# A change to a kernel

A Trainium2 kernel in Tile for eight cores. Each change is traced through the code before it is run; then its result is given, and at the end why.

## The inputs

From the reference program:

~~~python
kernel_name = 'mk_sandwich_d1_jaxref_r8_130b8c'
~~~

The reference program's inputs, by name, type and shape, before any split over the cores:

~~~text
L0_attn_x: bfloat16 [16, 512, 128]
L0_attn_Wq: bfloat16 [128, 128]
L0_attn_bq: bfloat16 [128]
L0_attn_Wk: bfloat16 [128, 128]
L0_attn_bk: bfloat16 [128]
L0_attn_Wv: bfloat16 [128, 128]
L0_attn_bv: bfloat16 [128]
L0_attn_Wp: bfloat16 [128, 128]
L0_attn_bp: bfloat16 [128]
L0_ffn_gate_w: bfloat16 [128, 16]
L0_ffn_gate_b: bfloat16 [16]
L0_ffn_w1: bfloat16 [16, 128, 176]
L0_ffn_b1: bfloat16 [16, 176]
L0_ffn_w3: bfloat16 [16, 128, 176]
L0_ffn_b3: bfloat16 [16, 176]
L0_ffn_w2: bfloat16 [16, 176, 128]
L0_ffn_b2: bfloat16 [16, 128]
L0_ffn_sw1: bfloat16 [128, 352]
L0_ffn_sb1: bfloat16 [352]
L0_ffn_sw3: bfloat16 [128, 352]
L0_ffn_sb3: bfloat16 [352]
L0_ffn_sw2: bfloat16 [352, 128]
L0_ffn_sb2: bfloat16 [128]
~~~

## The kernel

This version passes the check below.

~~~python
import functools
import math
import numpy as np
import concourse.bass as bass
from concourse import mybir
from concourse.kernels.custom_comms.operand import get_peer_info
from concourse.libnrt import ArmIdentity
dt = mybir.dt
AF = mybir.ActivationFunctionType
ALU = mybir.AluOpType
PSUM = bass.MemoryType.PSUM
BF, F32, F16 = dt.bfloat16, dt.float32, dt.float16
NTOK, C, NH, HS = 1024, 128, 16, 8
B, T, NT, HT = 2, 512, 4, 256
E, INTER, NCH = 16, 176, 22
SH, SHP = 352, 384
EPS = 1e-5
LIMIT = 75.0
def input_shard_spec():
    return {"L0_attn_x": (("core_a", "core_b", "hbm"), None, None)}
def const_table():
    p = np.arange(128)
    t = np.arange(T, dtype=np.float64)
    inv = 1.0 / 10000.0 ** (np.arange(HS // 2) * 2.0 / HS)
    ang = t[None, :] * inv[(p % HS) // 2][:, None]
    kmask = ((p[:, None] // HS) % 4 == np.arange(4)[None, :]).astype(np.float64)
    sel = np.zeros((128, 128))
    for e in range(E):
        sel[e, 8 * e : 8 * e + 8] = 1.0
    iota = np.tile(np.arange(E, dtype=np.float64), (128, 1))
    hind = (p[:, None] // HS == np.arange(NH)[None, :]).astype(np.float64)
    c = np.arange(128)
    hsel = np.zeros((128, 4, 128))
    for q in range(4):
        hsel[(8 * (c // 8) + 2 * q + 64) % 128, q, c] = 1.0
    parts = [np.cos(ang), np.sin(ang), np.eye(128), sel, kmask, iota, hind, hsel.reshape(128, 512)]
    return np.concatenate(parts, axis=1).astype(np.float16)
N_PT, N_S, N_A = 8, 8, 5
BIAS = dict(G=1.4, A=0.3)
LAG = dict(P=0.0, A=0.0, V=0.1, G=0.1)
class Task:
    def __init__(self, fn, alts, deps, acq, rel, prio, at):
        self.fn, self.alts, self.deps, self.acq, self.rel, self.prio, self.at = fn, alts, [d for d in deps if d], acq, rel, prio, at
        self.t1 = self.eng = None
class Plan:
    def __init__(self, **bufs):
        self.tasks, self.bufs = [], bufs
        self.allocs = {k: [] for k in bufs}
        self.owner = {}
    def add(self, eng, us, fn, deps=(), acq=None, rel=(), prio=5, at=0.0, alt=None):
        alts = [(eng, us)] + ([alt] if alt else [])
        t = Task(fn, alts, deps, acq, rel, prio, at)
        self.tasks.append(t)
        return t
    def ready(self, t, eng):
        r = t.at
        for d in t.deps:
            r = max(r, d.t1 + (LAG[eng[0]] if d.eng[-1] == eng[0] else 0.2 if d.eng[0] == "P" else 0.14))
        if t.acq:
            slots = self.allocs[t.acq]
            i = len(slots) - self.bufs[t.acq]
            if i >= 0:
                if slots[i] is None:
                    return None
                r = max(r, slots[i] + 0.14)
        return r
    def run(self):
        free = dict(P=6.0, A=5.4, V=0.9, G=1.8)
        users = {}
        for t in self.tasks:
            t.wait = len(t.deps)
            for d in t.deps:
                users.setdefault(d, []).append(t)
        front = [t for t in self.tasks if not t.wait]
        n = 0
        while front:
            best = None
            for t in front:
                opts = []
                r0 = 0.0
                for eng, us in t.alts:
                    r = self.ready(t, eng)
                    if r is not None:
                        st = max([r] + [free[e] for e in eng])
                        r0 = max(r0, r)
                        opts.append((st + us + (BIAS[t.alts[1][0]] if eng == "V" and len(t.alts) > 1 else 0), st, eng, us))
                if not opts:
                    continue
                _, st, eng, us = min(opts)
                key = st + 0.03 * min(t.prio, 6) - 0.05 * min(st - r0, 8.0)
                if best is None or key < best[0]:
                    best = (key, st, eng, us, t)
            if best is None:
                raise RuntimeError("the plan is stuck")
            _, st, eng, us, t = best
            front.remove(t)
            n += 1
            t.t1, t.eng = st + us, eng
            if eng == "P" and st - free["P"] > 0.3:
                self.fill(int((st - free["P"] - 0.15) / 0.085))
            for e in eng:
                free[e] = t.t1
            if t.acq:
                self.owner[t] = (t.acq, len(self.allocs[t.acq]))
                self.allocs[t.acq].append(None)
            for o in t.rel:
                pool, i = self.owner[o]
                self.allocs[pool][i] = t.t1
            _i0=Plan.nc.next_id()
            t.fn(eng) if len(t.alts) > 1 else t.fn()
            print("\nTK %7.2f %5.2f %s %s %d %d"%(st,us,eng,t.fn.__qualname__.split("<locals>.")[-1]+("@" if t.acq is None else "@"+t.acq),_i0,Plan.nc.next_id()))
            for u in users.get(t, ()):
                u.wait -= 1
                if not u.wait:
                    front.append(u)
        assert n == len(self.tasks)
        return max(free.values())
def kernel(tc, ins, outs):
    nc = tc.nc
    out = outs[0][:, :, :].rearrange("b t c -> (b t) c")
    I = {k[3:]: v for k, v in ins.items()}
    V, G, S, PE, SY = nc.vector, nc.gpsimd, nc.scalar, nc.tensor, nc.sync
    with (
        tc.tile_pool(name="const", bufs=1) as cp,
        tc.tile_pool(name="act", bufs=2) as ap,
        tc.tile_pool(name="small", bufs=8) as sp,
        tc.tile_pool(name="work", bufs=N_A) as wp,
        tc.tile_pool(name="silu", bufs=N_S) as slp,
        tc.tile_pool(name="exact", bufs=1) as xp,
        tc.tile_pool(name="keep", bufs=4) as xp2,
        tc.tile_pool(name="probs", bufs=N_PT) as ptp,
        tc.tile_pool(name="psS", bufs=2, space=PSUM) as psS,
        tc.tile_pool(name="psA", bufs=1, space=PSUM) as psA,
        tc.tile_pool(name="psH", bufs=2, space=PSUM) as psH,
        tc.tile_pool(name="psY", bufs=1, space=PSUM) as psY,
        tc.tile_pool(name="dram", bufs=1, space=bass.MemoryType.DRAM) as dp,
        tc.manual_schedule(
            engines={mybir.EngineType.Activation, mybir.EngineType.PE, mybir.EngineType.DVE, mybir.EngineType.Pool}
        ),
    ):
        zero = cp.tile([128, T], BF, name="zero")
        V.memset(zero[:], 0.0)
        xs = cp.tile([128, B * NT, C], BF, name="xs")
        xin = I["attn_x"][:, :, :].rearrange("b (t p) c -> p (b t) c", p=128)
        SY.dma_start(xs[:, 0:NT, :], xin[:, 0:NT, :])
        tab = const_table()
        ctab = nc.inline_tensor(tab, "ctab")
        cst = cp.tile([128, tab.shape[1]], F16, name="cst")
        wsb = cp.tile([128, 4, C], BF, name="wsb")
        brow = cp.tile([1, 4, C], BF, name="brow")
        wn = ("attn_Wq", "attn_Wk", "attn_Wv", "attn_Wp")
        bn = ("attn_bq", "attn_bk", "attn_bv", "attn_bp")
        for i in (0, 1):
            S.dma_start(brow[:, i, :], I[bn[i]][None, :])
        S.dma_start(cst[:], ctab[:, :])
        SY.dma_start(xs[:, NT:, :], xin[:, NT:, :])
        for i in (1, 0, 2):
            SY.dma_start(wsb[:, i, :], I[wn[i]][:, :])
        SY.dma_start(wsb[:, 3, :], I[wn[3]][:, :])
        for i in (2, 3):
            SY.dma_start(brow[:, i, :], I[bn[i]][None, :])
        o = 2 * T
        cosT, sinT = cst[:, 0:T], cst[:, T:o]
        ident, self_, kmask, iota = cst[:, o : o + 128], cst[0 : E + 1, o + 128 : o + 256], cst[:, o + 256 : o + 260], cst[:, o + 260 : o + 276]
        hind, hsel = cst[:, o + 276 : o + 292], cst[:, o + 292 : o + 804].rearrange("p (q c) -> p q c", q=4)
        xr = cp.tile([128, B, 2, 2, C], BF, name="xr")
        for b in range(B):
            SY.dma_start(xr[:, b, :, :, :], I["attn_x"][b, :, :].rearrange("(f p t) c -> p f t c", f=2, t=2))
        NW = E * INTER
        NF = SHP + NW
        wraw = [cp.tile([128, NF], BF, name=f"wraw{i}") for i in range(2)]
        wrow = [cp.tile([128, NF], BF, name=f"wrow{i}") for i in range(2)]
        graw = cp.tile([128, 2, E], BF, name="graw")
        w2s = cp.tile([128, NCH, C], BF, name="w2s")
        sw2 = cp.tile([128, 3, C], BF, name="sw2")
        SY.dma_start(graw[0:1, 0, :], I["ffn_gate_b"][None, :])
        SY.dma_start(graw[1:, 0, :], I["ffn_gate_w"][1:, :])
        for i in range(2):
            SY.dma_start(wrow[i][0:1, :].rearrange("p (a c) -> p a c", c=400), zero[0:1, 0:400].unsqueeze(1).to_broadcast([1, NF // 400, 400]))
        SY.dma_start(graw[0:1, 1, :], zero[0:1, 0:E])
        SY.dma_start(graw[1:, 1, :], I["ffn_gate_w"][0:1, :].to_broadcast([127, E]))
        for i in range(2):
            n = "13"[i]
            SY.dma_start(wraw[i][0:1, 0:SH], I["ffn_sb" + n][None, :])
            SY.dma_start(wraw[i][1:, 0:SH], I["ffn_sw" + n][1:, :])
            SY.dma_start(wrow[i][1:, 0:SH], I["ffn_sw" + n][0:1, :].to_broadcast([127, SH]))
        for i in range(2):
            n = "13"[i]
            SY.dma_start(wraw[i][0:1, SHP:], I["ffn_b" + n][:, :].rearrange("e h -> (e h)")[None, :])
            SY.dma_start(wraw[i][1:, SHP:].rearrange("d (e h) -> d e h", e=E), I["ffn_w" + n][:, 1:, :].rearrange("e d h -> d e h"))
            SY.dma_start(wrow[i][1:, SHP:].rearrange("d (e h) -> d e h", e=E), I["ffn_w" + n][:, 0:1, :].rearrange("e d h -> d e h").to_broadcast([127, E, INTER]))
        SY.dma_start(sw2[:, 0:2, :], I["ffn_sw2"][0:256, :].rearrange("(c p) d -> p c d", p=128))
        SY.dma_start(sw2[0:96, 2, :], I["ffn_sw2"][256:352, :])
        SY.dma_start(w2s[:], I["ffn_w2"][:, :, :].rearrange("e (r c) d -> (e r) c d", c=NCH))
        b2a = cp.tile([E + 1, C], BF, name="b2a")
        SY.dma_start(b2a[0:E, :], I["ffn_b2"][:, :])
        SY.dma_start(b2a[E : E + 1, :], I["ffn_sb2"][None, :])
        ones = cp.tile([1, T], BF, name="ones")
        V.memset(ones[:], 1.0)
        mhalf = cp.tile([128, NT], F32, name="mhalf")
        V.memset(mhalf[:], -0.5)
        vz = [cp.tile([128, NT, NH, 32], F16, name=f"vz{b}") for b in range(B)]
        G.memset(vz[0][:], 0.0)
        kzs = [cp.tile([128, 4, T], F16, name=f"kz{b}") for b in range(B)]
        ybank = psY.tile([128, 2, 2, C], F32, name="y")
        def keep_warm(n):
            for _ in range(n):
                PE.matmul(abank[:, 320:T], zero[:, 0:128], zero[:, 0 : T - 320], start=False, stop=True, skip_group_check=True)
        wrot = cp.tile([128, 2, C], BF, name="wrot")
        brot = cp.tile([1, 2, C], BF, name="brot")
        for i in (1, 0):
            for dst, src in ((brot[:, i, :], brow[:, i, :]), (wrot[:, i, :], wsb[:, i, :])):
                d2 = dst.rearrange("p (h two) -> p h two", two=2)
                s2 = src.rearrange("p (h two) -> p h two", two=2)
                S.activation(d2[:, :, 0], s2[:, :, 1], AF.Copy, scale=-1.0)
                S.activation(d2[:, :, 1], s2[:, :, 0], AF.Copy)
        abank = psA.tile([128, T], F32, name="av")
        bcp = abank[:, 0:4]
        PE.matmul(abank[:], zero[:, 0:128], zero[:], start=True, stop=True, skip_group_check=True)
        keep_warm(44)
        for i in (1, 0):
            PE.matmul(bcp[:, 2 * i : 2 * i + 1], brow[:, i, :], ones[:, 0:1], start=True, stop=True, skip_group_check=True)
            PE.matmul(bcp[:, 2 * i + 1 : 2 * i + 2], brot[:, i, :], ones[:, 0:1], start=True, stop=True, skip_group_check=True)
        bcol = cp.tile([128, 4], F32, name="bcol")
        base = cp.tile([128, 2], F32, name="base")
        hind32 = cp.tile([128, NH], F32, name="hind32")
        onez = cp.tile([128, 4, 4, 32], F16, name="onez")
        wfold = [cp.tile([128, SHP + NW], F16, name=f"wfold{i}") for i in range(2)]
        gwf = cp.tile([128, E], F16, name="gwf")
        wpc = cp.tile([128, C], F16, name="wpc")
        bpc = cp.tile([1, C], F16, name="bpc")
        def pool_constants():
            G.memset(onez[:], 0.0)
            for i in range(4):
                for q in range(4):
                    G.memset(onez[:, i, q, HS * i + 2 * q : HS * i + 2 * q + 2], 1.0)
            G.memset(base[:], math.exp(1.0 / math.sqrt(HS)))
            for i in range(2):
                G.memset(wraw[i][:, SH:SHP], 0.0)
                G.memset(wrow[i][:, SH:SHP], 0.0)
            G.tensor_copy(hind32[:], hind)
        PIECES = ((0, 0), (0, 1), (1, 1), (1, 0))
        yfin = {p: cp.tile([128, 2, C], BF, name=f"yfin{p[0]}{p[1]}") for p in PIECES}
        recv = {p: dp.tile([8, HT, C], BF, name=f"recv{p[0]}{p[1]}") for p in PIECES}
        def stats(srcs):
            st = sp.tile([128, NT, 6], F32, name="st")
            mv = sp.tile([128, NT, 2], F32, name="mv")
            ve = sp.tile([128, NT], F32, name="ve")
            n = len(srcs)
            for t, s in enumerate(srcs):
                V.bn_stats(st[:, t, :], s)
            for t in range(n):
                V.bn_aggr(mv[:, t, :], st[:, t, :])
            V.tensor_scalar_add(ve[:, 0:n], mv[:, 0:n, 1], EPS)
            return mv, ve, n
        def rstd(mv, ve, n):
            rs = sp.tile([128, NT], F32, name="rs")
            G.tensor_tensor(rs[:, 0:n], ve[:, 0:n], mhalf[:, 0:n], op=ALU.pow)
            return mv, rs
        def normalize(eng, dst, src, mv, rs, t):
            eng.tensor_scalar(dst, src, mv[:, t, 0:1], rs[:, t : t + 1], op0=ALU.subtract, op1=ALU.mult)
        def transposes(srcs):
            pt = psH.tile([128, T], F16, name="h")
            for t, s in enumerate(srcs):
                PE.transpose(pt[:, 128 * t : 128 * t + 128], s, ident)
            return pt[:, 0 : 128 * len(srcs)]
        X2, QK, GUARD, Y, F = {}, {}, {}, {}, {}
        GENG = (mybir.EngineType.SP, mybir.EngineType.DVE, mybir.EngineType.Pool)
        PA, PB, PC, PD = PIECES
        plan = Plan(S=2, H=2, A=1, Y=2, pt=N_PT, s=N_S, a=N_A, a2=N_A)
        add = plan.add
        X, QKT, KZ, VZ = {}, {}, {}, {}
        mode = [None]
        plan.fill = keep_warm
        def load_batch(b, prio, at):
            D = {}
            def f_stats():
                D["st"] = stats([xs[:, NT * b + t, :] for t in range(NT)])
            def f_pow():
                D["st"] = rstd(*D["st"])
            def f_norm():
                D["xn"] = ap.tile([128, NT, C], F16, name="xn")
                for t in range(NT):
                    normalize(V if b == 0 else G, D["xn"][:, t, :], xs[:, NT * b + t, :], *D["st"], t)
            def f_tr():
                D["pt"] = transposes([D["xn"][:, t, :] for t in range(NT)])
            def f_xT():
                D["xT"] = ap.tile([128, T], F16, name="xT")
                if b == 0:
                    S.activation(D["xT"][:], D["pt"], AF.Copy)
                else:
                    V.tensor_copy(D["xT"][:], D["pt"])
            t = add("V", 1.2, f_stats, prio=prio, at=at)
            t = add("G", 1.0, f_pow, [t], prio=prio)
            t = add("V", 0.9, f_norm, [t], prio=prio) if b == 0 else add("G", 3.1, f_norm, [t], prio=prio)
            t = tr = add("P", 0.5, f_tr, [t], acq="H", prio=prio)
            t = xT = add("A", 0.5, f_xT, [t], rel=[tr], prio=prio) if b == 0 else add("V", 0.6, f_xT, [t], rel=[tr], prio=prio)
            rot = {}
            def rotated(i):
                pool = "S" if b == 0 else "H"
                halves = []
                if b == 0:
                    def f_proj():
                        D["p", i] = psS.tile([128, 2, T], F32, name="su")
                        for m in range(2):
                            PE.matmul(D["p", i][:, m, :], (wrot if m else wsb)[:, i, :], D["xT"][:], start=True, stop=True)
                    p = add("P", 0.8, f_proj, [xT], acq="S", prio=prio)
                    for m in range(2):
                        def f_bias(m=m):
                            D["t", i, m] = wp.tile([128, T], F16, name="t1")
                            S.activation(D["t", i, m][:], D["p", i][:, m, :], AF.Identity, bias=bcol[:, 2 * i + m : 2 * i + m + 1])
                        def f_mul(m=m):
                            V.tensor_tensor(D["t", i, m][:], D["t", i, m][:], sinT if m else cosT, op=ALU.mult)
                        a = add("A", 0.6, f_bias, [p, t_bcol], rel=[p] if m else (), prio=prio)
                        halves.append(add("V", 0.35, f_mul, [a], prio=prio))
                else:
                    for m in range(2):
                        def f_proj(m=m):
                            D["p", i, m] = psH.tile([128, T], F32, name="h")
                            PE.matmul(D["p", i, m][:], (wrot if m else wsb)[:, i, :], D["xT"][:], start=True, stop=True)
                        def f_rope(m=m):
                            D["t", i, m] = wp.tile([128, T], F16, name="t1")
                            V.scalar_tensor_tensor(
                                D["t", i, m][:], D["p", i, m][:], bcol[:, 2 * i + m : 2 * i + m + 1], sinT if m else cosT, op0=ALU.add, op1=ALU.mult
                            )
                        p = add("P", 0.25, f_proj, [xT], acq="H", prio=prio)
                        halves.append(add("V", 0.67, f_rope, [p, t_bcol], rel=[p], prio=prio))
                def f_sum():
                    D["r", i] = cp.tile([128, T], F16, name=f"rot{i}{b}")
                    V.tensor_tensor(D["r", i][:], D["t", i, 0][:], D["t", i, 1][:], op=ALU.add)
                rot[i] = add("V", 0.35, f_sum, halves, prio=prio)
            rotated(1)
            rotated(0)
            QKT[b] = rot[0]
            for i in range(4):
                def f_mask(eng, i=i):
                    (V if eng == "V" else G).tensor_scalar_mul(kzs[b][:, i, :], D["r", 1][:], kmask[:, i : i + 1])
                KZ[b, i] = add("V", 0.27, f_mask, [rot[1]], prio=prio + i // 2, alt=("G", 1.2))
            def f_pv():
                D["pv"] = pv = psH.tile([128, NT, C], F32, name="h")
                for t in range(NT):
                    PE.matmul(pv[:, t, :], D["xT"][:, 128 * t : 128 * t + 128], wsb[:, 2, :], start=True, stop=True, skip_group_check=True)
            def f_place():
                v = vz[b][:]
                V.tensor_copy(
                    bass.AP(v.tensor, v.offset, [v.ap[0], [128, 4 * NT], [32 + HS, 4], [1, HS]]),
                    D["pv"][:].rearrange("p t (j i d) -> p (t j) i d", i=4, d=HS),
                )
            p = add("P", 0.4, f_pv, [xT], acq="H", prio=prio + 2)
            VZ[b] = add("V", 0.6, f_place, [p, t_vz1 if b else None], rel=[p], prio=prio + 2)
            QK[b] = D
            def f_max(i):
                if i == 0:
                    D["m"] = sp.tile([128, 2], F32, name="mqk")
                V.tensor_reduce(D["m"][:, i : i + 1], D["r", i][:], mybir.AxisListType.X, ALU.max, apply_absolute_value=True)
            def f_prod():
                D["pr"] = sp.tile([128, 1], F32, name="pr")
                V.tensor_tensor(D["pr"][:], D["m"][:, 0:1], D["m"][:, 1:2], op=ALU.mult)
            def f_bd():
                D["pbd"] = psH.tile([1, NH], F32, name="h")
                PE.matmul(D["pbd"][:], D["pr"][:], hind32[:], start=True, stop=True)
            def f_flag():
                bd = sp.tile([1, 1], F32, name="bd")
                V.reduce_max(bd[:], D["pbd"][:], axis=mybir.AxisListType.X)
                D["fl"] = sp.tile([1, 1], dt.int32, name="flag")
                V.tensor_single_scalar(D["fl"][:], bd[:], LIMIT * math.sqrt(HS), op=ALU.is_le)
            def f_load():
                GUARD[b] = nc.values_load(D["fl"][:], engines=GENG, min_val=0, max_val=1)
            t = add("V", 0.6, lambda: f_max(0), [rot[0]], prio=9)
            t = add("V", 0.6, lambda: f_max(1), [rot[1], t], prio=9)
            t = add("V", 0.07, f_prod, [t], prio=9)
            t = p = add("P", 0.1, f_bd, [t, t_const], acq="H", prio=9)
            t = add("V", 0.3, f_flag, [t], rel=[p], prio=9)
            D["guard"] = add("VG", 0.3, f_load, [t], prio=9)
        WP, WF, WG = [], [], []
        def fold_weights():
            D = {}
            def f_centre(dst, src, n):
                wm = cp.tile([n, 1], F32, name=f"wm{n}")
                V.reduce_sum(wm[:], src, axis=mybir.AxisListType.X)
                V.tensor_scalar_mul(wm[:], wm[:], 1.0 / C)
                V.tensor_scalar(dst[:], src, wm[:], None, op0=ALU.subtract)
            def f_bv():
                D["bv"] = psH.tile([128, 1], F32, name="h")
                PE.matmul(D["bv"][:], brow[:, 2, :], ones[:, 0:1], start=True, stop=True)
            def f_bvc():
                D["bvc"] = cp.tile([128, 1], BF, name="bvc")
                V.tensor_copy(D["bvc"][:], D["bv"][:])
            def f_bvp():
                D["bvp"] = psH.tile([1, C], F32, name="h")
                PE.matmul(D["bvp"][:], D["bvc"][:], wsb[:, 3, :], start=True, stop=True)
            def f_bp():
                bp = cp.tile([1, C], F32, name="bp")
                V.tensor_tensor(bp[:], D["bvp"][:], brow[:, 3, :], op=ALU.add)
                f_centre(bpc, bp[:], 1)
            WP.append(add("V", 0.7, lambda: f_centre(wpc, wsb[:, 3, :], 128), prio=6, at=15.0))
            t = h = add("P", 0.05, f_bv, acq="H", prio=6, at=15.0)
            t = add("V", 0.07, f_bvc, [t], rel=[h], prio=6)
            t = h = add("P", 0.1, f_bvp, [t], acq="H", prio=6)
            WP.append(add("V", 0.9, f_bp, [t], rel=[h], prio=6))
            WG.append(add("V", 0.1, lambda: V.tensor_tensor(gwf[:], graw[:, 0, :], graw[:, 1, :], op=ALU.subtract), prio=8, at=16.0))
            for c0 in [0] + list(range(SHP, NF, INTER * 4)):
                n = SHP if c0 == 0 else INTER * 4
                for i in range(2):
                    def f_fold(eng, c0=c0, n=n, i=i):
                        e = V if eng == "V" else G
                        e.tensor_tensor(wfold[i][:, c0 : c0 + n], wraw[i][:, c0 : c0 + n], wrow[i][:, c0 : c0 + n], op=ALU.subtract)
                    at = 16.0 if c0 == 0 else 22.0 if i == 0 else 27.0
                    WF.append(add("V", 0.07 + n / 1920, f_fold, [t_const], prio=8, at=at, alt=("G", 0.1 + n / 500)))
        last_act, phase = [None], [None]
        F, OUT = {}, {}
        def act_item(us, fn, deps, m, **kw):
            def f():
                mode[0] = m
                fn()
            if m != phase[0]:
                us += 1.3 if phase[0] else 0.0
                phase[0] = m
            last_act[0] = add("A", us, f, list(deps) + [last_act[0]], prio=0, **kw)
            return last_act[0]
        last_s = [None]
        def attend(p):
            b, half = p
            q0 = HT * half
            D = dict(AV=[], started=set(), av=abank)
            F[p] = D
            units = [(kb, ip) for kb in range(2 * half + 1) for ip in range(2)] + [(2 * half + 1, None)]
            for jp in range(2):
                for kb, ip in units:
                    yield one(p, b, half, q0, D, jp, kb, ip, jp == 1 and (kb, ip) == units[-1])
        def one(p, b, half, q0, D, jp, kb, ip, last):
            js = (2 * jp, 2 * jp + 1)
            iis = (2 * ip, 2 * ip + 1) if ip is not None else range(4)
            n = T // len(iis)
            U = {}
            def f_s():
                U["su"] = su = psS.tile([128, 2, T], F32, name="su")
                for x, i in enumerate(iis):
                    for jj, j in enumerate(js):
                        PE.matmul(
                            su[:, jj, n * x : n * x + n],
                            kzs[b][32 * j : 32 * j + 32, i, 128 * kb : 128 * kb + 128],
                            QK[b]["r", 0][32 * j : 32 * j + 32, q0 + HT - n : q0 + HT],
                            start=True,
                            stop=True,
                            skip_group_check=True,
                        )
            def f_e():
                U["pt"] = ptp.tile([128, 2, T], BF, name="pt")
                S.activation(U["pt"][:], U["su"][:], AF.Exp, scale=1.0 / math.sqrt(HS))
            def f_m():
                v = U["pt"][:].rearrange("p j (i q) -> p (j i) q", q=n)[:, :, 0:128]
                m = 2 * len(iis)
                G.affine_select(v, v, pattern=[[0, m], [1, 128]], compare_op=ALU.is_ge, fill=0.0, base=0, channel_multiplier=-1)
            def f_av():
                started = D["started"]
                for x, i in enumerate(iis):
                    for k in range(2):
                        for q in range((HT - n) // 64, 4) if k else (None,):
                            for j in js:
                                col = (j + 2) % 4 if k else j
                                at = slice(32 * col, 32 * col + 32)
                                src = U["pt"][:, j - js[0], n * x : n * x + n]
                                if k:
                                    c0 = 64 * q - (HT - n)
                                    args = D["av"][at, HT : HT + 64], onez[:, i, q, :], src[:, c0 : c0 + 64]
                                else:
                                    args = D["av"][at, HT - n : HT], vz[b][:, kb, 4 * j + i, :], src
                                PE.matmul(*args, start=col not in started, stop=True, tile_position=(0, 32 * col), skip_group_check=True)
                                started.add(col)
                keep_warm(2)
            ts = add("P", 0.31, f_s, [QKT[b], last_s[0]] + [KZ[b, i] for i in iis], acq="S", prio=0)
            last_s[0] = ts
            te = act_item(0.91, f_e, [ts], "exp", acq="pt", rel=[ts])
            tm = te
            if kb >= 2 * half:
                tm = add("G", 0.6 if ip is not None else 1.05, f_m, [te], prio=2)
            tv = add("P", 0.56, f_av, [tm, VZ[b], t_const, D["AV"][-1] if D["AV"] else None], acq=None if D["AV"] else "A", rel=[te], prio=4)
            D["AV"].append(tv)
            if last:
                chain(p, b, half, D)
        def exact(p):
            b, half = p
            qr, kr, yT = QK[b]["r", 0], QK[b]["r", 1], Y[p]
            dq, dk, dv = (dp.tile([C, T], F16, name=f"x{n}{b}{half}") for n in "qkv")
            with tc.If(GUARD[b] == 0):
                SY.dma_start(dq[:], qr[:])
                SY.dma_start(dk[:], kr[:])
                yat = xp.tile([128, 2, C], F16, name="xy")
                for h in range(NH):
                    hs = slice(HS * h, HS * h + HS)
                    for t in range(NT):
                        SY.dma_start(dv[hs, 128 * t : 128 * t + 128].rearrange("d p -> p d"), vz[b][:, t, h, HS * (h % 4) : HS * (h % 4) + HS])
                for h in range(NH):
                    hs = slice(HS * h, HS * h + HS)
                    qt = xp.tile([128, 2, HS], F16, name="xqt")
                    for t in range(2):
                        tt = 2 * half + t
                        SY.dma_start(qt[:, t, :], dq[hs, 128 * tt : 128 * tt + 128].rearrange("d p -> p d"))
                    kb = xp.tile([128, HS, T], F16, name="xkb")
                    SY.dma_start(kb[:], dk[hs, :].unsqueeze(0).to_broadcast([128, HS, T]))
                    vb = xp.tile([128, HS, T], F16, name="xvb")
                    SY.dma_start(vb[:], dv[hs, :].unsqueeze(0).to_broadcast([128, HS, T]))
                    b3 = [128, HS, T]
                    for t in range(2):
                        big = xp.tile(b3, F32, name="xbig")
                        G.tensor_tensor(big[:], kb[:], qt[:, t, :].unsqueeze(2).to_broadcast(b3), op=ALU.mult)
                        sc = xp.tile([128, T], F32, name="xsc")
                        V.reduce_sum(sc[:], big[:].rearrange("p d k -> p k d"), axis=mybir.AxisListType.X)
                        G.affine_select(
                            sc[:],
                            sc[:],
                            pattern=[[-1, T]],
                            compare_op=ALU.is_ge,
                            fill=-1e10,
                            base=HT * half + 128 * t,
                            channel_multiplier=1,
                        )
                        mx = xp.tile([128, 1], F32, name="xmx")
                        V.reduce_max(mx[:], sc[:], axis=mybir.AxisListType.X)
                        V.tensor_scalar(sc[:], sc[:], mx[:], None, op0=ALU.subtract)
                        pe = xp.tile([128, T], F32, name="xpe")
                        G.tensor_tensor(pe[:], base[:, 0:1].to_broadcast([128, T]), sc[:], op=ALU.pow)
                        V.reduce_sum(mx[:], pe[:], axis=mybir.AxisListType.X)
                        V.reciprocal(mx[:], mx[:])
                        big = xp.tile(b3, F32, name="xbig")
                        G.tensor_tensor(big[:], vb[:], pe[:].unsqueeze(1).to_broadcast(b3), op=ALU.mult)
                        o1 = xp.tile([128, HS], F32, name="xo")
                        V.reduce_sum(o1[:], big[:], axis=mybir.AxisListType.X)
                        G.tensor_scalar_mul(yat[:, t, hs], o1[:], mx[:])
                dy = dp.tile([128, 2, C], F16, name=f"xy{b}{half}")
                SY.dma_start(dy[:], yat[:])
                for t in range(2):
                    for c in (slice(0, 64), slice(64, 128)):
                        SY.dma_start(yT[c, 128 * t : 128 * t + 128], dy[:, t, c].rearrange("p c -> c p"))
        def chain(p, b, half, D):
            pr = 1
            bc = [128, 2, E]
            def f_avs(eng):
                D["avs"] = ap.tile([128, HT], F32, name="avs")
                if eng == "A":
                    S.activation(D["avs"][:], D["av"][:, 0:HT], AF.Copy)
                else:
                    V.tensor_copy(D["avs"][:], D["av"][:, 0:HT])
            def f_rec():
                D["rc"] = ap.tile([128, 64], F16, name="rc")
                with nc.allow_low_precision("probabilities are bf16"):
                    V.reciprocal(D["rc"][:], D["av"][:, HT : HT + 64])
            def f_rb():
                D["rb"] = psH.tile([128, HT], F32, name="h")
                for q in range(4):
                    PE.matmul(D["rb"][:, 64 * q : 64 * q + 64], hsel[:, q, :], D["rc"][:], start=True, stop=True, skip_group_check=True)
            def f_y():
                Y[p] = xp2.tile([128, HT], F16, name="yT")
                V.tensor_tensor(Y[p][:], D["avs"][:], D["rb"][:], op=ALU.mult)
            def f_po():
                yTv = Y[p][:].rearrange("c (p t) -> c t p", t=2)
                D["po"] = po = psH.tile([128, 2, C], F32, name="h")
                for t in range(2):
                    PE.matmul(po[:, t, :], yTv[:, t, :], wpc[:], start=(t == 0), stop=False, skip_group_check=True)
                    PE.matmul(po[:, t, :], ones[:, 0:128], bpc[:], start=False, stop=True, skip_group_check=True)
            def f_pos(eng):
                D["pos"] = ap.tile([128, 2, C], F32, name="pos")
                if eng == "A":
                    S.activation(D["pos"][:], D["po"][:], AF.Copy)
                else:
                    V.tensor_copy(D["pos"][:], D["po"][:])
            def f_st():
                D["st"] = stats([D["pos"][:, t, :] for t in range(2)])
            def f_pow():
                D["st"] = rstd(*D["st"])
            def f_x2():
                X2[p] = x2 = xp2.tile([128, 2, C], F32, name="x2")
                rs = D["st"][1]
                for t in range(2):
                    V.scalar_tensor_tensor(x2[:, t, :], D["pos"][:, t, :], rs[:, t : t + 1], xr[:, b, half, t, :], op0=ALU.mult, op1=ALU.add)
                D["st"] = stats([x2[:, t, :] for t in range(2)])
            def f_pow2():
                f_pow()
                D["xn"] = ap.tile([128, 2, C], F16, name="xn2")
                G.memset(D["xn"][:, :, 0:1], 1.0)
            def f_norm():
                for t in range(2):
                    normalize(V, D["xn"][:, t, 1:], X2[p][:, t, 1:], *D["st"], t)
            def f_tr():
                D["pt"] = transposes([D["xn"][:, t, :] for t in range(2)])
            def f_xT():
                D["xT"] = D["xs1"] = xp2.tile([128, HT], F16, name="xT2")
                V.tensor_copy(D["xT"][:], D["pt"])
            def f_pg():
                D["pg"] = pg = psH.tile(bc, F32, name="h")
                for t in range(2):
                    PE.matmul(pg[:, t, :], D["xT"][:, 128 * t : 128 * t + 128], gwf[:], start=True, stop=True, skip_group_check=True)
            def f_lg():
                D["lg"] = sp.tile(bc, F32, name="lg")
                V.tensor_copy(D["lg"][:], D["pg"][:])
            def f_max():
                lg = D["lg"]
                D["mx"] = mx = sp.tile([128, 2, 8], F32, name="mx")
                for t in range(2):
                    V.max(mx[:, t, :], lg[:, t, :])
                D["dl"] = dl = sp.tile(bc, F32, name="dl")
                V.tensor_tensor(dl[:], lg[:], mx[:, :, 0:1].to_broadcast(bc), op=ALU.subtract)
            def f_th():
                D["th"] = sp.tile(bc, F32, name="th")
                D["tanh"] = mode[0] == "silu"
                if D["tanh"]:
                    S.activation(D["th"][:], D["dl"][:], AF.Tanh, scale=0.5)
                else:
                    S.activation(D["th"][:], D["dl"][:], AF.Exp)
            def f_oh():
                ix = sp.tile([128, 2, 8], dt.uint32, name="ix")
                for t in range(2):
                    V.max_index(ix[:, t, :], D["mx"][:, t, :], D["lg"][:, t, :])
                ixf = sp.tile([128, 2, 2], F32, name="ixf")
                V.tensor_copy(ixf[:], ix[:, :, 0:2])
                iob = iota.unsqueeze(1).to_broadcast(bc)
                D["oh"] = oh = sp.tile(bc, F32, name="oh")
                oh2 = sp.tile(bc, F32, name="oh2")
                V.tensor_tensor(oh[:], iob, ixf[:, :, 0:1].to_broadcast(bc), op=ALU.is_equal)
                V.tensor_tensor(oh2[:], iob, ixf[:, :, 1:2].to_broadcast(bc), op=ALU.is_equal)
                V.tensor_tensor(oh[:], oh[:], oh2[:], op=ALU.add)
            def f_cw():
                ex = th = D["th"]
                if D["tanh"]:
                    dn = sp.tile(bc, F32, name="dn")
                    V.tensor_scalar(dn[:], th[:], -1.0, 1.0, op0=ALU.mult, op1=ALU.add)
                    V.reciprocal(dn[:], dn[:])
                    ex = sp.tile(bc, F32, name="ex")
                    V.scalar_tensor_tensor(ex[:], th[:], 1.0, dn[:], op0=ALU.add, op1=ALU.mult)
                sm = sp.tile([128, 2], F32, name="sm")
                V.reduce_sum(sm[:], ex[:], axis=mybir.AxisListType.X)
                V.reciprocal(sm[:], sm[:])
                oh = D["oh"]
                V.tensor_tensor(oh[:], oh[:], ex[:], op=ALU.mult)
                D["cw"] = cw = sp.tile([128, 2, E + 1], F16, name="cw")
                V.memset(cw[:, :, E : E + 1], 1.0)
                V.tensor_tensor(cw[:, :, 0:E], oh[:], sm[:].unsqueeze(2).to_broadcast(bc), op=ALU.mult)
            def f_pc():
                D["pc"] = pc = psH.tile([E + 1, HT], F16, name="h")
                for t in range(2):
                    PE.transpose(pc[:, 128 * t : 128 * t + 128], D["cw"][:, t, :], ident)
            def f_cwT(eng):
                D["cwT"] = xp2.tile([E + 1, HT], F16, name="cwT")
                if eng == "A":
                    S.activation(D["cwT"][:], D["pc"][:], AF.Copy)
                else:
                    V.tensor_copy(D["cwT"][:], D["pc"][:])
            def f_pb():
                D["pb"] = psH.tile([128, HT], F32, name="h")
                PE.matmul(D["pb"][:], self_, D["cwT"][:], start=True, stop=True)
            def f_cwb(eng):
                D["cwb"] = xp2.tile([128, HT], BF, name="cwb")
                if eng == "A":
                    S.activation(D["cwb"][:], D["pb"][:], AF.Copy)
                else:
                    V.tensor_copy(D["cwb"][:], D["pb"][:])
            t = add("V", 0.45, f_rec, D["AV"], prio=pr)
            ty = add("V", 0.33, f_avs, [t], rel=[D["AV"][0]], prio=pr, alt=("A", 0.4))
            t = h = add("P", 0.12, f_rb, [t], acq="H", prio=pr)
            t = add("V", 0.4, f_y, [t, ty], rel=[h], prio=pr)
            t = add("VG", 0.7, lambda: exact(p), [t, QK[b]["guard"]], prio=pr)
            t = h = add("P", 0.5, f_po, [t] + WP, acq="H", prio=pr)
            t = add("V", 0.33, f_pos, [t], rel=[h], prio=pr, alt=("A", 0.4))
            t = add("V", 0.8, f_st, [t], prio=pr)
            t = add("G", 0.66, f_pow, [t], prio=pr)
            t = add("V", 1.33, f_x2, [t], prio=pr)
            t = add("G", 0.7, f_pow2, [t], prio=pr)
            t = add("V", 0.51, f_norm, [t], prio=pr)
            t = h = add("P", 0.3, f_tr, [t], acq="H", prio=pr)
            t = D["t_x"] = add("V", 0.33, f_xT, [t], rel=[h], prio=pr)
            t = h = add("P", 0.1, f_pg, [t] + WG, acq="H", prio=pr)
            lg = add("V", 0.15, f_lg, [t], rel=[h], prio=pr)
            t = add("V", 0.4, f_max, [lg], prio=pr)
            th = add("A", 0.2, f_th, [t], prio=pr)
            oh = add("V", 0.93, f_oh, [t], prio=pr)
            t = add("V", 1.2, f_cw, [th, oh], prio=pr)
            t = h = add("P", 0.25, f_pc, [t], acq="H", prio=pr)
            t = D["t_cwT"] = add("V", 0.33, f_cwT, [t], rel=[h], prio=pr, alt=("A", 0.4))
            t = h = add("P", 0.12, f_pb, [t], acq="H", prio=pr)
            D["t_cwb"] = add("V", 0.33, f_cwb, [t], rel=[h], prio=pr, alt=("A", 0.4))
        w1v, w3v = (w[:, SHP:].rearrange("d (p c) -> d p c", c=NCH) for w in wfold)
        groups = [[(wfold[0][:, 128 * k : 128 * k + 128], wfold[1][:, 128 * k : 128 * k + 128], sw2[0 : min(128, SH - 128 * k), k, :]) for k in range(3)]]
        for c0 in range(0, NCH, 4):
            groups.append([(w1v[:, :, c], w3v[:, :, c], w2s[:, c, :]) for c in range(c0, min(c0 + 4, NCH))])
        NG = len(groups)
        last_out, sends = [None], []
        last_g, last_a = [None], [None]
        def feed(p):
            D = F[p]
            f_first = [True]
            y = ybank[:, PIECES.index(p) % 2, :, :]
            outs_p = []
            for g in range(NG):
                G_ = {}
                n = len(groups[g])
                def f_up(g=g, G_=G_):
                    G_["su"] = su = psS.tile([128, 4, HT], F32, name="su")
                    for k, (wa, _, _) in enumerate(groups[g]):
                        PE.matmul(su[:, k, :], wa, D["xs1"][:], start=True, stop=True, skip_group_check=True)
                def f_silu(n=n, G_=G_):
                    G_["s"] = s = slp.tile([128, 4, HT], BF, name="s")
                    S.activation(s[:, 0:n, :], G_["su"][:, 0:n, :], AF.Silu)
                wf = WF[0:2] if g == 0 else WF
                ts = add("P", 0.13 * n, f_up, [D["t_x"], last_s[0]] + wf, acq="S", prio=0)
                last_s[0] = ts
                te = act_item(0.05 + 0.215 * n, f_silu, [ts], "silu", acq="s", rel=[ts])
                for k0 in range(0, n, 2):
                    m = min(2, n - k0)
                    R = {}
                    def f_g(g=g, k0=k0, m=m, R=R):
                        R["pg"] = pg = psH.tile([128, 2, HT], F32, name="h")
                        for k in range(m):
                            PE.matmul(pg[:, k, :], groups[g][k0 + k][1], D["xs1"][:], start=True, stop=True, skip_group_check=True)
                    def f_a(k0=k0, m=m, R=R, G_=G_):
                        R["a"] = a = wp.tile([128, 2, HT], BF, name="a")
                        V.tensor_tensor(a[:, 0:m, :], R["pg"][:, 0:m, :], G_["s"][:, k0 : k0 + m, :], op=ALU.mult)
                    def f_c(eng, m=m, R=R):
                        a2 = wp.tile([128, 2, HT], BF, name="a2")
                        e = V if eng == "V" else G
                        e.tensor_tensor(a2[:, 0:m, :], R["a"][:, 0:m, :], D["cwb"][:].unsqueeze(1).to_broadcast([128, m, HT]), op=ALU.mult)
                        R["a"] = a2
                    def f_out(g=g, k0=k0, m=m, R=R):
                        for k in range(m):
                            wo = groups[g][k0 + k][2]
                            for t in range(2):
                                PE.matmul(
                                    y[:, t, :],
                                    R["a"][0 : wo.shape[0], k, 128 * t : 128 * t + 128],
                                    wo,
                                    start=f_first[0],
                                    stop=False,
                                    skip_group_check=True,
                                )
                                f_first[0] = False
                    tg = last_g[0] = add("P", 0.13 * m, f_g, [te, last_g[0]], acq="H", prio=4)
                    final = k0 + m == n
                    ta = last_a[0] = add("V", 0.07 + 0.267 * m, f_a, [tg, te, last_a[0]], acq="a", rel=[tg, te] if final else [tg], prio=4)
                    src = ta
                    if g:
                        src = add("V", 0.07 + 0.133 * m, f_c, [ta, D["t_cwb"]], acq="a2", rel=[ta], prio=4, alt=("G", 0.1 + 0.52 * m))
                    to = add("P", 0.13 * m, f_out, [src, last_out[0]], acq=None if outs_p else "Y", rel=[src], prio=4)
                    last_out[0] = to
                    outs_p.append(to)
                if g < NG - 1:
                    yield
            def f_b2():
                for t in range(2):
                    PE.matmul(y[:, t, :], D["cwT"][:, 128 * t : 128 * t + 128], b2a[:], start=False, stop=(t == 1), skip_group_check=True)
            def f_st():
                D["st"] = stats([y[:, t, :] for t in range(2)])
            def f_pow():
                D["st"] = rstd(*D["st"])
            def f_nrm():
                D["tmp"] = tmp = ap.tile([128, 2, C], F32, name="tmp")
                for t in range(2):
                    normalize(V, tmp[:, t, :], y[:, t, :], *D["st"], t)
            def f_add():
                V.tensor_tensor(yfin[p][:], D["tmp"][:], X2[p][:], op=ALU.add)
            t = last_out[0] = add("P", 0.12, f_b2, [last_out[0], D["t_cwT"]], prio=4)
            t = add("V", 0.8, f_st, [t], prio=2)
            t = add("G", 0.66, f_pow, [t], prio=2)
            t = add("V", 0.65, f_nrm, [t], rel=[outs_p[0]], prio=2)
            t = add("V", 0.35, f_add, [t], prio=2)
            sends.append(add("G", 1.5, lambda: send(p), [t] + sends[-1:], prio=3))
            yield
        col = tc.collective(replica_groups=[list(range(8))], shared_outs=[recv[p][:] for p in PIECES], sems=4)
        due = []
        def send(p):
            b, half = p
            row = T * b + HT * half
            SY.dma_start(out[row : row + HT, :].rearrange("(p t) c -> p t c", t=2), yfin[p][:])
            due.append(p)
            take = [due.pop(0) for _ in range(len(due) if p is ORDER[-1] else len(due) - 1)]
            for arm in tc.SwitchCoreId([mybir.EngineType.Pool, mybir.EngineType.SP]):
                r = arm.logical % 8
                if r != 0:
                    peer = to_rank0(arm.node_id_4, arm.logical)
                    cc.remote_dma(
                        recv[p][r, :, :].rearrange("(p t) c -> p t c", t=2),
                        yfin[p][:],
                        remote_sem=cc.sems[PIECES.index(p)],
                        pid=peer.peer_pid,
                        routing_id=peer.peer_routing_id,
                        dma_engine_mask=peer.peer_dma_mask,
                    )
                else:
                    n_in = sum(to_rank0(arm.node_id_4, arm.logical + q).peer_dma_mask.bit_count() for q in range(1, 8))
                    for d in take:
                        row = T * d[0] + HT * d[1]
                        cc.wait_entry_barrier(synchronizes=[recv[d][:]])
                        cc.wait_inc(cc.sems[PIECES.index(d)], n_in, acquire=[recv[d][:]])
                        SY.dma_start(
                            out.rearrange("(r n) c -> r n c", r=8)[1:8, row : row + HT, :].rearrange("r t c -> r (t c)"),
                            recv[d][1:8, :, :].rearrange("r t c -> r (t c)"),
                        )
        t_bcol = add("V", 0.07, lambda: V.tensor_copy(bcol[:], bcp), at=6.8, prio=2)
        t_const = add("G", 1.5, pool_constants, prio=4, at=6.5)
        t_vz1 = add("G", 1.75, lambda: G.memset(vz[1][:], 0.0), prio=6, at=14.0)
        load_batch(0, 1, 2.8)
        load_batch(1, 7, 7.5)
        fold_weights()
        ORDER = [PA, PB, PC, PD]
        units = {p: attend(p) for p in PIECES}
        feeds = {p: feed(p) for p in PIECES}
        def run(gens, p, n=99):
            for _ in range(n):
                if next(gens[p], "end") == "end":
                    break
        run(units, PA)
        run(units, PB)
        run(units, PC, 3)
        run(feeds, PA)
        run(feeds, PB, 4)
        run(units, PC)
        run(units, PD)
        run(feeds, PB)
        run(feeds, PC)
        run(feeds, PD)
        with col as cc:
            Plan.nc = nc
            plan.run()
@functools.cache
def logical_map(node):
    arms = [ArmIdentity(k + 128 * node, n=512) for k in range(128)]
    return {a.logical: a.pa for a in arms}
@functools.cache
def to_rank0(node, logical):
    m = logical_map(node)
    return get_peer_info(m[logical], m[logical - logical % 8])
~~~

## The check

Each version is built for the chip and then run in the instruction-level simulator with its race detector on. The run must end, and the outputs must be finite and agree with the reference within bounds. A version can fail by a data race, a semaphore race, a deadlock, NaN or inf, wrong values, a read of memory that it has not written, or a refusal by the build. The simulator fills memory that was never written with NaN and refuses most reads of bytes that still belong to an earlier tile. Tile gives a tile its slot at its first write; tiles of one tag take their slots in the order in which the code first writes them, while other ready work may be reordered; a deadlock over slots is found when the kernel is built. The race detector takes semaphore waits and drains, with what follows from them, as order. Queue order serves between TensorE's matmuls and transposes, except in the row-tile case below; on another engine it does not order a compute instruction's write after an earlier compute instruction's read, whatever the distance. It also counts as data races, when nothing orders them, two engines on one PSUM bank and 32-partition quadrant, reads included; two matmuls from different row tiles of one tiling mode into one bank and quadrant; and two Pool instructions in which different Q7 cores both read or both write the same 16 partitions, the cores being counted from each operand's start partition. A wait on an engine's compute instruction covers its earlier compute instructions. Most reads of SBUF or PSUM bytes last written under another tensor's name are refused, padding included.

## Change 1, to the kernel above

~~~diff
--- before.py
+++ after.py
@@ -41,7 +41,7 @@
 class Task:
     def __init__(self, fn, alts, deps, acq, rel, prio, at):
         self.fn, self.alts, self.deps, self.acq, self.rel, self.prio, self.at = fn, alts, [d for d in deps if d], acq, rel, prio, at
-        self.t1 = self.eng = None
+        self.t1 = self.eng = self.cols = None
 class Plan:
     def __init__(self, **bufs):
         self.tasks, self.bufs = [], bufs
@@ -66,7 +66,7 @@
         return r
     def run(self):
         free = dict(P=6.0, A=5.4, V=0.9, G=1.8)
-        users = {}
+        users, past, lack = {}, [], 0
         for t in self.tasks:
             t.wait = len(t.deps)
             for d in t.deps:
@@ -97,7 +97,16 @@
             n += 1
             t.t1, t.eng = st + us, eng
             if eng == "P" and st - free["P"] > 0.3:
-                self.fill(int((st - free["P"] - 0.15) / 0.085))
+                gap = int((st - free["P"] - 0.15) / 0.1)
+                past.append((st, 192 * gap))
+                self.fill(gap)
+            if eng == "P":
+                past.append((t.t1, t.cols or 1900 * us))
+                past = [x for x in past if x[0] > t.t1 - 3.4]
+                if t.cols == 512:
+                    lack = max(0, min(3, math.ceil((3400 - sum(x[1] for x in past)) / 192)))
+                    t.t1 += 0.1 * lack
+                    past.append((t.t1, 192 * lack))
             for e in eng:
                 free[e] = t.t1
             if t.acq:
@@ -108,6 +117,8 @@
                 self.allocs[pool][i] = t.t1
             _i0=Plan.nc.next_id()
             t.fn(eng) if len(t.alts) > 1 else t.fn()
+            if t.cols == 512:
+                self.fill(lack)
             print("\nTK %7.2f %5.2f %s %s %d %d"%(st,us,eng,t.fn.__qualname__.split("<locals>.")[-1]+("@" if t.acq is None else "@"+t.acq),_i0,Plan.nc.next_id()))
             for u in users.get(t, ()):
                 u.wait -= 1
@@ -424,21 +435,18 @@
             q0 = HT * half
             D = dict(AV=[], started=set(), av=abank)
             F[p] = D
-            units = [(kb, ip) for kb in range(2 * half + 1) for ip in range(2)] + [(2 * half + 1, None)]
-            for jp in range(2):
-                for kb, ip in units:
-                    yield one(p, b, half, q0, D, jp, kb, ip, jp == 1 and (kb, ip) == units[-1])
-        def one(p, b, half, q0, D, jp, kb, ip, last):
-            js = (2 * jp, 2 * jp + 1)
-            iis = (2 * ip, 2 * ip + 1) if ip is not None else range(4)
-            n = T // len(iis)
+            units = [(kb, (i,)) for kb in range(2 * half + 1) for i in range(4)] + [(2 * half + 1, (0, 1)), (2 * half + 1, (2, 3))]
+            for kb, iis in units:
+                yield one(p, b, half, q0, D, kb, iis, (kb, iis) == units[-1])
+        def one(p, b, half, q0, D, kb, iis, last):
+            n = HT // len(iis)
             U = {}
             def f_s():
-                U["su"] = su = psS.tile([128, 2, T], F32, name="su")
+                U["su"] = su = psS.tile([128, 4, HT], F32, name="su")
                 for x, i in enumerate(iis):
-                    for jj, j in enumerate(js):
+                    for j in (0, 2, 1, 3):
                         PE.matmul(
-                            su[:, jj, n * x : n * x + n],
+                            su[:, j, n * x : n * x + n],
                             kzs[b][32 * j : 32 * j + 32, i, 128 * kb : 128 * kb + 128],
                             QK[b]["r", 0][32 * j : 32 * j + 32, q0 + HT - n : q0 + HT],
                             start=True,
@@ -446,21 +454,21 @@
                             skip_group_check=True,
                         )
             def f_e():
-                U["pt"] = ptp.tile([128, 2, T], BF, name="pt")
+                U["pt"] = ptp.tile([128, 4, HT], BF, name="pt")
                 S.activation(U["pt"][:], U["su"][:], AF.Exp, scale=1.0 / math.sqrt(HS))
             def f_m():
                 v = U["pt"][:].rearrange("p j (i q) -> p (j i) q", q=n)[:, :, 0:128]
-                m = 2 * len(iis)
+                m = 4 * len(iis)
                 G.affine_select(v, v, pattern=[[0, m], [1, 128]], compare_op=ALU.is_ge, fill=0.0, base=0, channel_multiplier=-1)
             def f_av():
                 started = D["started"]
                 for x, i in enumerate(iis):
                     for k in range(2):
                         for q in range((HT - n) // 64, 4) if k else (None,):
-                            for j in js:
+                            for j in range(4):
                                 col = (j + 2) % 4 if k else j
                                 at = slice(32 * col, 32 * col + 32)
-                                src = U["pt"][:, j - js[0], n * x : n * x + n]
+                                src = U["pt"][:, j, n * x : n * x + n]
                                 if k:
                                     c0 = 64 * q - (HT - n)
                                     args = D["av"][at, HT : HT + 64], onez[:, i, q, :], src[:, c0 : c0 + 64]
@@ -468,14 +476,14 @@
                                     args = D["av"][at, HT - n : HT], vz[b][:, kb, 4 * j + i, :], src
                                 PE.matmul(*args, start=col not in started, stop=True, tile_position=(0, 32 * col), skip_group_check=True)
                                 started.add(col)
-                keep_warm(2)
-            ts = add("P", 0.31, f_s, [QKT[b], last_s[0]] + [KZ[b, i] for i in iis], acq="S", prio=0)
+            ts = add("P", 0.2, f_s, [QKT[b], last_s[0]] + [KZ[b, i] for i in iis], acq="S", prio=0)
             last_s[0] = ts
             te = act_item(0.91, f_e, [ts], "exp", acq="pt", rel=[ts])
             tm = te
             if kb >= 2 * half:
-                tm = add("G", 0.6 if ip is not None else 1.05, f_m, [te], prio=2)
-            tv = add("P", 0.56, f_av, [tm, VZ[b], t_const, D["AV"][-1] if D["AV"] else None], acq=None if D["AV"] else "A", rel=[te], prio=4)
+                tm = add("G", 0.6 if n == HT else 1.05, f_m, [te], prio=2)
+            tv = add("P", 0.38, f_av, [tm, VZ[b], t_const, D["AV"][-1] if D["AV"] else None], acq=None if D["AV"] else "A", rel=[te], prio=4)
+            ts.cols, tv.cols = 256, 512
             D["AV"].append(tv)
             if last:
                 chain(p, b, half, D)
~~~

### Trace

1. The hunks in order.
   - `Task.__init__` gains `cols`.
   - `run` gains `past` and `lack`. The idle-gap fill divides by 0.1, and a task with `cols == 512` lengthens its own `t1`.
   - After `t.fn`, such a task calls `self.fill(lack)`, which is `keep_warm` on `abank[:, 320:512]`.
   - `attend` lists units as `(kb, iis)` with no `jp`.
   - `f_s` makes `su` `[128, 4, HT]` (pool psS, tag `su`), with j in the order 0, 2, 1, 3.
   - `f_e` and `f_m` use `pt` `[128, 4, HT]` and `m = 4 * len(iis)`.
   - `f_av` runs all four j and drops `keep_warm(2)`.
   - The `add` costs change, and `ts.cols, tv.cols = 256, 512` is set.

2. Planner. `cols` is None on other tasks, so `t.cols or 1900 * us` is numeric. With `cols == 512`, `lack` is an integer from 0 to 3. `t.t1` is extended before `free[e] = t.t1` and before the release loop writes `allocs`. `gap` is at least 1, since `st - free > 0.3` gives (0.3 - 0.15) / 0.1. Only the issue order changes. Every dependency is still in `deps`, so `front` cannot omit a task, and the pool counts in `Plan(...)` are unchanged. Nothing here makes the plan stick.

3. Unit count and cover. For half 0 the list is kb = 0 with i = 0..3, then kb = 1 with (0,1) and (2,3): six units. For half 1 it is 12 + 2 = 14. `run(units, PC, 3)` takes three of PC's 14, and a later `run` takes the rest. The last pair `(2*half+1, (2,3))` sets `last`, so `chain` is called once. Every (i, j, kb) is covered: each unit does four j, and n is 256 for one i or 128 for two. Cover is complete.

4. Shapes. `su` is 4 × 256 × 4 bytes = 4096 bytes, two banks, as `[128, 2, 512]` was. `f_up` already uses this shape under this tag. `pt` is 2048 bytes in bf16, as before. For one i, x = 0 and n = 256 fill all of `su[:, j, :]`. For two, x = 0 and 1 fill 0:128 and 128:256. So `f_e` reads only written columns. No size or unwritten-read fault.

5. Mask. With n = 256, `v` is `(j i)` = 4 rows of the first 128 queries, m = 4; at kb = 2*half these are the diagonal block, while queries 128..255 keep all keys. With n = 128, `v` has 8 rows, m = 8, and queries start at q0 + 128, diagonal again. `affine_select` runs on SBUF on Pool, in place, as before. Values are right.

6. Accumulation in `abank`. Does a late `start=True` clear a sum? In the first unit n is 256, and k = 0 visits columns 0, 1, 2, 3, each with `start=True` and then added to `started`. The k = 1 matmuls use col `(j + 2) % 4`, already in the set. Later units all use `start=False`. Each column tile is its own quadrant, and one start clears bits only over the bank × quadrant written. The denominators in 256:320 find clear bits and overwrite first, then add. For n = 128 the q range is 2..3 and c0 is 0 and 64, in range. The order of starts closes it.

7. Fill after `f_av`. It writes `abank[:, 320:512]` with zeros and `start=False`, disjoint from 0:320. Its operands have all 128 rows. If DVE or ScalarE reads `av` afterwards, that is a two-engine pair on one tensor, ordered by Tile. The removed `keep_warm(2)` carried no wait that anything else used. The `av` matmuls also contract over 128 partitions, so they are column tiles of one row position.

8. Row tiles in `f_s`. `kzs[b][32 * j : 32 * j + 32, ...]` and the query operand start at partition 32j, so j = 0..3 are four 32-row tiles. Where does each write? `su[:, j, ...]` begins at byte 1024 × j: j = 0 at 0, j = 1 at 1024, j = 2 at 2048, j = 3 at 3072. Banks are 2048 bytes, so j = 0 and 1 share the first bank and j = 2 and 3 share the second. The output covers all 128 partitions, hence all four quadrants. Before, `su[:, jj, ...]` gave each of two row tiles a whole 2048-byte bank.

9. Does the order 0, 2, 1, 3 separate them? On the first trip, j = 0 writes bank 0 from row tile 0, j = 2 writes bank 1 from row tile 64, then j = 1 writes bank 0 from row tile 32. Between j = 0 and j = 1 there is one matmul and no semaphore or drain. The Trainium skill's PSUM page says different row tiles may not access one bank at the same time and that software must synchronise them; it records a collision error, or silently wrong sums, for that case. Its TensorE page says matmuls in distinct row groups run concurrently, with starts about 4 ns apart. A 256-column matmul takes over 100 ns, so spacing of one matmul does not keep the writes apart.

10. Could Tile add a wait between them? Two TensorE instructions in one tile get queue order only, and the check states that queue order does not serve across row tiles. The slot wait on `su` covers only the first write against the previous unit's `f_e`. The pair (0, 1) thus stays unordered, as does (2, 3). In a middle trip (kb = 1, i = 2 of PC) the banks are the same. In the last units, with two i, x = 1 j = 0 also follows x = 0 j = 1 into bank 0. Every unit of every piece has the conflict.

11. Ranking. Steps 2 to 7 leave no slot cycle, mask error, lost sum or unwritten read. The conflict of steps 8 to 10 exists on every schedule, starting with the first score unit of PA. The expected result is a data race report on the PSUM bank shared by two row tiles.

Verdict before the run: it fails with a data race (chance of passing: 5 in 100).

### Result

The version failed with a data race.

~~~text
concourse.bass_interp.WorkerRaceCondition: Worker process crashed during simulation: 1 (exit code 1), 2 (exit code 1), 3 (exit code 1), 4 (exit code 1), 5 (exit code 1), 6 (exit code 1), 7 (exit code 1), 8 (exit code 1)
Worker 1 raised bass_rust.PsumBankConflict: PSUM bank conflict (core 0): PE WRITE(su_464) and the earlier PE WRITE(su_464) both use PSUM bank 0, partitions 0-31, and nothing orders them: the earlier instruction is PE instruction #198 and engine PE is only synchronized with PE instructions through #136. PSUM collision: two Tensor Engine matmuls from different row tiles (stationary operands at SBUF partitions 0 and 32, tiling mode 32x128) write the same PSUM bank quadrant (partitions 0-127 and 0-127) without ordering. The PE array runs different row tiles of one tiling mode concurrently; on trn2 [cut]
Prior Instruction I-465 :  PE Matmult wait:S[DVE_88]>=35 out=[dt.float32@su_464_set:[[1024, 128], [1, 256]]] in=[dt.float16@rot00_430_set:[[512, 32], [1, 256]], dt.float16@kz0_192_set:[[2048, 32], [1, 128]]] start_tensor_calc=True stop_tensor_calc=True tile_size=(32, 128) tile_position=(0, 0) ldweights=False  layer=timed_kernel
Current Instruction I-467 :  PE Matmult out=[dt.float32@su_464_set+256:[[1024, 128], [1, 256]]] in=[dt.float16@rot00_430_set+16384:[[512, 32], [1, 256]], dt.float16@kz0_192_set+65536:[[2048, 32], [1, 128]]] start_tensor_calc=True stop_tensor_calc=True tile_size=(32, 128) tile_position=(32, 0) ldweights=False  layer=timed_kernel
Prior Instruction Traceback:
File "kernel.py", line 830, in kernel
plan.run()
File "kernel.py", line 119, in run
t.fn(eng) if len(t.alts) > 1 else t.fn()
File "kernel.py", line 448, in f_s
PE.matmul(
~~~

## Trying a fix

Steps 8 to 10 already found this fault. The message's su_464 writes I-465 (stationary at partition 0) and I-467 (partition 32, offset +256) share bank 0, with PE synchronized only through #136, below #198. A repair must give each live row tile its own bank; PSUM is full, so one su tile can serve two j, while f_av keeps four.

~~~diff
--- before.py
+++ after.py
@@ -436,16 +436,17 @@
             D = dict(AV=[], started=set(), av=abank)
             F[p] = D
-            units = [(kb, (i,)) for kb in range(2 * half + 1) for i in range(4)] + [(2 * half + 1, (0, 1)), (2 * half + 1, (2, 3))]
+            units = [(kb, iis) for kb in range(2 * half + 1) for iis in ((0, 1), (2, 3))] + [(2 * half + 1, (0, 1, 2, 3))]
             for kb, iis in units:
-                yield one(p, b, half, q0, D, kb, iis, (kb, iis) == units[-1])
-        def one(p, b, half, q0, D, kb, iis, last):
-            n = HT // len(iis)
-            U = {}
+                U = {}
+                for jp in range(2):
+                    yield one(p, b, half, q0, D, U, jp, kb, iis, (kb, iis) == units[-1])
+        def one(p, b, half, q0, D, U, jp, kb, iis, last):
+            n = T // len(iis)
             def f_s():
-                U["su"] = su = psS.tile([128, 4, HT], F32, name="su")
+                U["su", jp] = su = psS.tile([128, 2, T], F32, name="su")
                 for x, i in enumerate(iis):
-                    for j in (0, 2, 1, 3):
+                    for jj, j in enumerate((2 * jp, 2 * jp + 1)):
                         PE.matmul(
-                            su[:, j, n * x : n * x + n],
+                            su[:, jj, n * x : n * x + n],
                             kzs[b][32 * j : 32 * j + 32, i, 128 * kb : 128 * kb + 128],
                             QK[b]["r", 0][32 * j : 32 * j + 32, q0 + HT - n : q0 + HT],
@@ -455,13 +456,14 @@
                         )
             def f_e():
-                U["pt"] = ptp.tile([128, 4, HT], BF, name="pt")
-                S.activation(U["pt"][:], U["su"][:], AF.Exp, scale=1.0 / math.sqrt(HS))
+                U["pt", jp] = ptp.tile([128, 2, T], BF, name="pt")
+                S.activation(U["pt", jp][:], U["su", jp][:], AF.Exp, scale=1.0 / math.sqrt(HS))
             def f_m():
-                v = U["pt"][:].rearrange("p j (i q) -> p (j i) q", q=n)[:, :, 0:128]
-                m = 4 * len(iis)
+                v = U["pt", jp][:].rearrange("p j (i q) -> p (j i) q", q=n)[:, :, 0:128]
+                m = 2 * len(iis)
                 G.affine_select(v, v, pattern=[[0, m], [1, 128]], compare_op=ALU.is_ge, fill=0.0, base=0, channel_multiplier=-1)
-            def f_av():
+            def f_av(x0):
                 started = D["started"]
-                for x, i in enumerate(iis):
+                for x in range(x0, x0 + len(iis) // 2):
+                    i = iis[x]
                     for k in range(2):
                         for q in range((HT - n) // 64, 4) if k else (None,):
@@ -469,5 +471,5 @@
                                 col = (j + 2) % 4 if k else j
                                 at = slice(32 * col, 32 * col + 32)
-                                src = U["pt"][:, j, n * x : n * x + n]
+                                src = U["pt", j // 2][:, j % 2, n * x : n * x + n]
                                 if k:
                                     c0 = 64 * q - (HT - n)
@@ -477,5 +479,6 @@
                                 PE.matmul(*args, start=col not in started, stop=True, tile_position=(0, 32 * col), skip_group_check=True)
                                 started.add(col)
-            ts = add("P", 0.2, f_s, [QKT[b], last_s[0]] + [KZ[b, i] for i in iis], acq="S", prio=0)
+            ts = add("P", 0.31, f_s, [QKT[b], last_s[0]] + [KZ[b, i] for i in iis], acq="S", prio=0)
+            ts.cols = 256
             last_s[0] = ts
             te = act_item(0.91, f_e, [ts], "exp", acq="pt", rel=[ts])
@@ -483,7 +486,19 @@
             if kb >= 2 * half:
                 tm = add("G", 0.6 if n == HT else 1.05, f_m, [te], prio=2)
-            tv = add("P", 0.38, f_av, [tm, VZ[b], t_const, D["AV"][-1] if D["AV"] else None], acq=None if D["AV"] else "A", rel=[te], prio=4)
-            ts.cols, tv.cols = 256, 512
-            D["AV"].append(tv)
+            U["te", jp], U["tm", jp] = te, tm
+            if jp == 0:
+                return
+            for x0 in (0, len(iis) // 2):
+                tv = add(
+                    "P",
+                    0.38,
+                    lambda x0=x0: f_av(x0),
+                    [U["tm", 0], U["tm", 1], VZ[b], t_const, D["AV"][-1] if D["AV"] else None],
+                    acq=None if D["AV"] else "A",
+                    rel=[U["te", 0], U["te", 1]] if x0 else (),
+                    prio=4,
+                )
+                tv.cols = 512
+                D["AV"].append(tv)
             if last:
                 chain(p, b, half, D)
~~~

Each su tile now takes two row tiles, one per 2048-byte bank, and a reused slot is ordered through the exp that read it. Each f_av task still covers four column tiles at 512 columns, with all four starts before any denominator. The new risk is slot bookkeeping: two pt tiles stay held until the second f_av. Eight pt slots and the exp order leave room, and byte totals match the passing kernel. A hidden fault in the changed planner weighs less. Chance of passing: 86 in 100.

The patched version passed the check.

The pass bears out one bank per row tile, and with the planner's `past`, `lack` and fill kept it also covers those; nothing ran on a chip. The fault is cured. One bank per row tile was not the only repair, as "must" suggests: a wait between two row tiles' writes to one bank would also have met the rule. Given up are four row tiles and four j per exp; `f_av` keeps all four columns. `run(units, PC, 3)` now stops inside a unit, and `ts.cols = 256` likely undercounts a score group whose matmuls fill 512 columns per bank.

## Why change 1 failed

The deciding rule is in the stated check and the Trainium skill's PSUM page: matmuls from different row tiles of one tiling mode may not write one bank and quadrant at once, and software must order them.

Before the change, `[128, 2, T]` gave each of the two row tiles in a score group a whole bank. A later group in the same slot waited for the exp that had read it.

A chip is open to harm too: that page measured error 1004 for such writes at four or more fp32 columns per matmul, and these have at least 128. The silently wrong sums were at one or two columns.

The trace in hindsight. Steps 8 to 10 decided it.

Step 2 is right that `gap` is at least 1, but its "Only the issue order changes" is false: `self.fill(lack)`, the new divisor and the new costs also change how many `keep_warm` matmuls are emitted.

Step 10 is wrong to tie the slot wait on `su` to the previous unit's `f_e`: psS has two slots, so the wait is for the reader of the tile two allocations earlier under that tag. The pairs inside one tile stay unordered all the same.

The failing version reached the simulator, so its plan did not stick and the build took its shapes. The crash left the values and the ordering of steps 3 to 7 untested there. The patched version keeps the planner hunks, so its pass supports that the fill of step 7 is ordered. It also supports step 6's order of starts, since the first `f_av` still visits all four columns before any denominator. The unit list, score shapes and mask count of steps 3 to 5 were replaced, so no run settles the values they give.

To carry over. When matmuls of one tiling mode whose stationary operands start at different 32-partition rows write PSUM, work out the bytes of each row tile's output and check that no two row tiles share a 2 KiB bank and 32-partition quadrant without a wait or an explicit drain between them; spacing them by another matmul is not order.
